# Start-up of the first sequence: how the head-0 projection weights reach SBUF, and when the later layer-norm tiles are loaded, normalised and transposed

A Trainium2 kernel in raw Bass for eight cores, reviewed for correctness before it was run.

## The reference

~~~python
import numpy as np
import jax
import jax.numpy as jnp
def _softmax(x, axis=-1):
    return jax.nn.softmax(x, axis=axis)
def _gelu(x):
    return jax.nn.gelu(x, approximate=True)
def _silu(x):
    return jax.nn.silu(x)
def _sigmoid(x):
    return jax.nn.sigmoid(x)
def _layernorm(x, axis=-1, eps=1e-5):
    m = jnp.mean(x, axis=axis, keepdims=True)
    v = jnp.var(x, axis=axis, keepdims=True)
    return (x - m) / jnp.sqrt(v + eps)
def _scatter_add(tgt, idx, src, axis=0):
    return tgt.at[idx].add(src)
def _segment_sum(src, seg, n):
    return jax.ops.segment_sum(src, seg, n)
kernel_name = 'mk_recurrent_d1_jaxref_1024_1e9bef'
def setup_inputs(seed: int = 0):
    np.random.seed(seed)
    _w = jnp.asarray
    def _L0_attn_setup():
        import jax, jax.numpy as jnp
        import numpy as np
        D_MODEL = 1024
        NUM_HEADS = 4
        KEY_DIM = 1024
        VALUE_DIM = 2048
        HEAD_QK = KEY_DIM // NUM_HEADS
        HEAD_V = VALUE_DIM // NUM_HEADS
        EPS = 1e-05
        CHUNK = 64
        ROPE_BASE = 10000.0
        def apply_rotary(q, k):
            n, d = (q.shape[1], q.shape[-1])
            inv_freq = 1.0 / ROPE_BASE ** (jnp.arange(0, d, 2, dtype=jnp.float32) / d)
            t = jnp.arange(n, dtype=jnp.float32)
            freqs = jnp.outer(t, inv_freq)
            cos = jnp.cos(freqs)[None, :, None, :]
            sin = jnp.sin(freqs)[None, :, None, :]
            def rot(x):
                x1, x2 = jnp.split(x, 2, axis=-1)
                return jnp.concatenate([x1 * cos - x2 * sin, x2 * cos + x1 * sin], axis=-1)
            return (rot(q), rot(k))
        def chunk_retention(q, k, v, gamma, chunk=CHUNK):
            B, H, N, dk = q.shape
            dv = v.shape[-1]
            NC = N // chunk
            qc = jnp.moveaxis(q.reshape(B, H, NC, chunk, dk), 2, 0)
            kc = jnp.moveaxis(k.reshape(B, H, NC, chunk, dk), 2, 0)
            vc = jnp.moveaxis(v.reshape(B, H, NC, chunk, dv), 2, 0)
            idx = jnp.arange(chunk)
            rel = idx[:, None] - idx[None, :]
            D = jnp.where(rel >= 0, gamma[:, None, None] ** rel, 0.0)
            cross_q = (gamma[:, None] ** (idx + 1))[None, :, :, None]
            cross_k = (gamma[:, None] ** (chunk - 1 - idx))[None, :, :, None]
            gC = (gamma ** chunk)[None, :, None, None]
            def step(S, qkv):
                qb, kb, vb = qkv
                attn = jnp.einsum('bhid,bhjd->bhij', qb, kb) * D[None]
                o_intra = jnp.einsum('bhij,bhjd->bhid', attn, vb)
                o_inter = jnp.einsum('bhid,bhde->bhie', qb * cross_q, S)
                S_new = gC * S + jnp.einsum('bhjd,bhje->bhde', kb * cross_k, vb)
                return (S_new, o_intra + o_inter)
            S0 = jnp.zeros((B, H, dk, dv), dtype=q.dtype)
            _, o = jax.lax.scan(step, S0, (qc, kc, vc))
            return jnp.moveaxis(o, 0, 2).reshape(B, H, N, dv)
        def rmsnorm(x, w):
            var = jnp.mean(x * x, axis=-1, keepdims=True)
            return x * jax.lax.rsqrt(var + EPS) * w
        key = jax.random.key(seed)
        ks = jax.random.split(key, 7)
        B, N = (2, 4096)
        s = 0.02
        return {'x': jax.random.normal(ks[0], (B, N, D_MODEL), dtype=jnp.float32), 'Wq': jax.random.normal(ks[1], (D_MODEL, D_MODEL), dtype=jnp.float32) * s, 'Wk': jax.random.normal(ks[2], (D_MODEL, D_MODEL), dtype=jnp.float32) * s, 'Wv': jax.random.normal(ks[3], (D_MODEL, VALUE_DIM), dtype=jnp.float32) * s, 'Wg': jax.random.normal(ks[4], (D_MODEL, VALUE_DIM), dtype=jnp.float32) * s, 'Wo': jax.random.normal(ks[5], (VALUE_DIM, D_MODEL), dtype=jnp.float32) * s, 'gn_weight': jnp.ones((HEAD_V,), dtype=jnp.float32)}
    _L0_attn_in = _L0_attn_setup()
    def _L0_ffn_setup():
        import jax, jax.numpy as jnp
        import numpy as np
        DIM = 1024
        HIDDEN = 3072
        SCALE = 1.0 / 127.0
        def _dequant(w_int, dtype):
            return w_int.astype(dtype) * jnp.asarray(SCALE, dtype)
        key = jax.random.key(seed)
        k_x, k_g, k_u, k_d = jax.random.split(key, 4)
        x = jax.random.normal(k_x, (4, 2048, DIM), dtype=jnp.float32)
        w_gate = jax.random.randint(k_g, (HIDDEN, DIM), -127, 128, dtype=jnp.int32)
        w_up = jax.random.randint(k_u, (HIDDEN, DIM), -127, 128, dtype=jnp.int32)
        w_down = jax.random.randint(k_d, (DIM, HIDDEN), -127, 128, dtype=jnp.int32)
        return {'x': x, 'w_gate': w_gate, 'w_up': w_up, 'w_down': w_down}
    _L0_ffn_in = _L0_ffn_setup()
    _d = {
        "L0_attn_x": _L0_attn_in["x"],
        "L0_attn_Wq": _L0_attn_in["Wq"],
        "L0_attn_Wk": _L0_attn_in["Wk"],
        "L0_attn_Wv": _L0_attn_in["Wv"],
        "L0_attn_Wg": _L0_attn_in["Wg"],
        "L0_attn_Wo": _L0_attn_in["Wo"],
        "L0_attn_gn_weight": _L0_attn_in["gn_weight"],
        "L0_ffn_w_gate": _L0_ffn_in["w_gate"],
        "L0_ffn_w_up": _L0_ffn_in["w_up"],
        "L0_ffn_w_down": _L0_ffn_in["w_down"],
    }
    _x0 = _d["L0_attn_x"]
    _d["L0_attn_x"] = jax.random.normal(jax.random.fold_in(jax.random.key(seed), 1), (16, 2048, 1024), dtype=_x0.dtype)
    del _x0
    return _d
def reference(L0_attn_x, L0_attn_Wq, L0_attn_Wk, L0_attn_Wv, L0_attn_Wg, L0_attn_Wo, L0_attn_gn_weight, L0_ffn_w_gate, L0_ffn_w_up, L0_ffn_w_down):
    def _L0_attn_ref(x, Wq, Wk, Wv, Wg, Wo, gn_weight):
        import jax, jax.numpy as jnp
        import numpy as np
        D_MODEL = 1024
        NUM_HEADS = 4
        KEY_DIM = 1024
        VALUE_DIM = 2048
        HEAD_QK = KEY_DIM // NUM_HEADS
        HEAD_V = VALUE_DIM // NUM_HEADS
        EPS = 1e-05
        CHUNK = 64
        ROPE_BASE = 10000.0
        def apply_rotary(q, k):
            n, d = (q.shape[1], q.shape[-1])
            inv_freq = 1.0 / ROPE_BASE ** (jnp.arange(0, d, 2, dtype=jnp.float32) / d)
            t = jnp.arange(n, dtype=jnp.float32)
            freqs = jnp.outer(t, inv_freq)
            cos = jnp.cos(freqs)[None, :, None, :]
            sin = jnp.sin(freqs)[None, :, None, :]
            def rot(x):
                x1, x2 = jnp.split(x, 2, axis=-1)
                return jnp.concatenate([x1 * cos - x2 * sin, x2 * cos + x1 * sin], axis=-1)
            return (rot(q), rot(k))
        def chunk_retention(q, k, v, gamma, chunk=CHUNK):
            B, H, N, dk = q.shape
            dv = v.shape[-1]
            NC = N // chunk
            qc = jnp.moveaxis(q.reshape(B, H, NC, chunk, dk), 2, 0)
            kc = jnp.moveaxis(k.reshape(B, H, NC, chunk, dk), 2, 0)
            vc = jnp.moveaxis(v.reshape(B, H, NC, chunk, dv), 2, 0)
            idx = jnp.arange(chunk)
            rel = idx[:, None] - idx[None, :]
            D = jnp.where(rel >= 0, gamma[:, None, None] ** rel, 0.0)
            cross_q = (gamma[:, None] ** (idx + 1))[None, :, :, None]
            cross_k = (gamma[:, None] ** (chunk - 1 - idx))[None, :, :, None]
            gC = (gamma ** chunk)[None, :, None, None]
            def step(S, qkv):
                qb, kb, vb = qkv
                attn = jnp.einsum('bhid,bhjd->bhij', qb, kb) * D[None]
                o_intra = jnp.einsum('bhij,bhjd->bhid', attn, vb)
                o_inter = jnp.einsum('bhid,bhde->bhie', qb * cross_q, S)
                S_new = gC * S + jnp.einsum('bhjd,bhje->bhde', kb * cross_k, vb)
                return (S_new, o_intra + o_inter)
            S0 = jnp.zeros((B, H, dk, dv), dtype=q.dtype)
            _, o = jax.lax.scan(step, S0, (qc, kc, vc))
            return jnp.moveaxis(o, 0, 2).reshape(B, H, N, dv)
        def rmsnorm(x, w):
            var = jnp.mean(x * x, axis=-1, keepdims=True)
            return x * jax.lax.rsqrt(var + EPS) * w
        B, N, _ = x.shape
        H = NUM_HEADS
        q1 = (x @ Wq).reshape(B, N, H, HEAD_QK)
        k1 = (x @ Wk).reshape(B, N, H, HEAD_QK)
        q1, k1 = apply_rotary(q1, k1)
        q = jnp.transpose(q1, (0, 2, 1, 3)) * HEAD_QK ** (-0.5)
        k = jnp.transpose(k1, (0, 2, 1, 3))
        v = jnp.transpose((x @ Wv).reshape(B, N, H, HEAD_V), (0, 2, 1, 3))
        gamma = 1.0 - jnp.exp2(-5.0 - jnp.arange(H, dtype=jnp.float32))
        o = chunk_retention(q, k, v, gamma)
        o = jnp.transpose(o, (0, 2, 1, 3))
        o = rmsnorm(o, gn_weight)
        g = jax.nn.silu(x @ Wg)
        o = o.reshape(B, N, VALUE_DIM) * g
        return o @ Wo
    def _L0_ffn_ref(x, w_gate, w_up, w_down):
        import jax, jax.numpy as jnp
        import numpy as np
        DIM = 1024
        HIDDEN = 3072
        SCALE = 1.0 / 127.0
        def _dequant(w_int, dtype):
            return w_int.astype(dtype) * jnp.asarray(SCALE, dtype)
        wg = _dequant(w_gate, x.dtype)
        wu = _dequant(w_up, x.dtype)
        wd = _dequant(w_down, x.dtype)
        gate = jnp.einsum('bsd,hd->bsh', x, wg)
        up = jnp.einsum('bsd,hd->bsh', x, wu)
        h = jax.nn.silu(gate) * up
        return jnp.einsum('bsh,dh->bsd', h, wd)
    x = L0_attn_x
    xn = _layernorm(x, axis=-1)
    s = _L0_attn_ref(xn, L0_attn_Wq, L0_attn_Wk, L0_attn_Wv, L0_attn_Wg, L0_attn_Wo, L0_attn_gn_weight)
    g = _silu(_L0_ffn_ref(xn, L0_ffn_w_gate, L0_ffn_w_up, L0_ffn_w_down))
    x = x + s * g
    return x
~~~

## The kernel before

This version passed the check below.

~~~python
import numpy as np
import ml_dtypes
import concourse.bass as bass
import concourse.mybir as mybir
from concourse.bass_utils import run_bass_kernel_spmd
BF = ml_dtypes.bfloat16
F32 = mybir.dt.float32
BF16 = mybir.dt.bfloat16
I32 = mybir.dt.int32
AF = mybir.ActivationFunctionType
ALU = mybir.AluOpType
NCORE = 8
SEQ = 2
T = 2048
D = 1024
H = 4
DV = 512
KC = D // 128
HID = 3072
HM = HID // 128
NB = 4
NCH = 16
EPS = 1e-5
Q127 = 1.0 / 127.0
SQRT2 = 1.4142135623730951
MAGIC = float(0x5F3759DF)
GAMMAS = [1.0 - 2.0 ** (-5.0 - h) for h in range(H)]
GC = [g ** 128 for g in GAMMAS]
class Sem:
    def __init__(self, nc, name):
        self.h = nc.alloc_semaphore(name)
        self.n = 0
class Lane:
    def __init__(self):
        self.q = []
        self.seen = {}
    def wait(self, *toks):
        for tok in toks:
            if tok is None:
                continue
            sem, v = tok
            if v <= 0 or self.seen.get(sem, 0) >= v:
                continue
            self.seen[sem] = v
            self.q.append((None, sem, v))
    def do(self, fn, sem=None, k=1):
        self.q.append((fn, sem, k))
        if sem is None:
            return None
        sem.n += k
        return (sem, sem.n)
    def replay(self, eng):
        for fn, sem, k in self.q:
            if fn is None:
                eng.wait_ge(sem.h, k)
            else:
                ins = fn(eng)
                if sem is not None:
                    ins.then_inc(sem.h, k)
def _host_consts():
    f = np.arange(128, dtype=np.float64)
    inv_freq = 1.0 / (10000.0 ** (2.0 * f / 256.0))
    ang = np.outer(inv_freq, np.arange(T, dtype=np.float64))
    cosb = np.cos(ang).astype(BF)
    sinb = np.sin(ang).astype(BF)
    j = np.arange(128)
    idm = np.zeros((128, 256), dtype=np.float64)
    idm[:, 0:128] = np.eye(128)
    idm[:, 128:256] = (j[None, :] >= j[:, None])
    sml = np.zeros((128, 8), dtype=np.float64)
    for h in range(H):
        sml[:, h] = GAMMAS[h] ** (127.0 - j)
        c = GAMMAS[h] ** (j + 1.0) / 16.0
        sml[:, 4 + h] = 1024.0 * EPS / (c * c)
    return cosb, sinb, idm.astype(BF), sml.astype(np.float32)
def build_nc():
    nc = bass.Bass("TRN2", target_bir_lowering=False)
    DT = nc.dram_tensor
    x_d = DT("x", [SEQ * T, D], F32, kind="ExternalInput")
    wq_d = DT("wq", [H, 128, 2048], F32, kind="ExternalInput")
    wk_d = DT("wk", [H, 128, 2048], F32, kind="ExternalInput")
    wv_d = DT("wv", [H, 128, 4096], F32, kind="ExternalInput")
    wg_d = DT("wgt", [H, 128, 4096], F32, kind="ExternalInput")
    wo_d = DT("wo", [128, 16 * D], F32, kind="ExternalInput")
    gn_d = DT("gn", [128, 4], F32, kind="ExternalInput")
    fgw_d = DT("fgw", [HM, 128, D], I32, kind="ExternalInput")
    fuw_d = DT("fuw", [HM, 128, D], I32, kind="ExternalInput")
    fdw_d = DT("fdw", [128, HM * D], I32, kind="ExternalInput")
    cos_d = DT("cosb", [128, T], BF16, kind="ExternalInput")
    sin_d = DT("sinb", [128, T], BF16, kind="ExternalInput")
    cst_d = DT("cst", [128, 136], F32, kind="ExternalInput")
    wgu_bf = DT("wgu_bf", [HM, 128, 2048], BF16, kind="Internal")
    og_sp = DT("og_sp", [SEQ * NCH, 128, 2048], BF16, kind="Internal")
    out_d = DT("out", [SEQ * T, D], F32, kind="ExternalOutput")
    base = (nc.sbuf_base + 31) // 32 * 32
    room = (nc.sbuf_usable_end - base) // 32 * 32
    nc.alloc_sbuf_tensor("arena", [128, room // 2], BF16)
    pos = [base]
    def at(name, cols, dt, offset):
        return nc.alloc_sbuf_tensor_at(name, [128, cols], dt, offset=offset)
    def take(nbytes):
        o = pos[0]
        pos[0] += (nbytes + 31) // 32 * 32
        assert pos[0] <= base + room, (pos[0], base + room)
        return o
    def new(name, cols, dt):
        return at(name, cols, dt, take(cols * (4 if dt == F32 else 2)))
    cos_sb = new("cos_sb", T, BF16)
    sin_sb = new("sin_sb", T, BF16)
    cst_sb = new("cst_sb", 136, F32)
    idm_sb = cst_sb[:, 0:128].bitcast(BF16)
    sml_sb = cst_sb[:, 128:136]
    gn_sb = new("gn_sb", 4, F32)
    ss_sb = new("ss_sb", 4, F32)
    st_sb = new("st_sb", 2 * 12, F32)
    mv_sb = new("mv_sb", 2 * 2, F32)
    nl_sb = new("nl_sb", 2 * 4, F32)
    nr_sb = new("nr_sb", 4 * 4, F32)
    xnT = new("xnT", KC * T, BF16)
    o_wo = take(32768)
    wo_sb = at("wo_sb", 16 * D, BF16, o_wo)
    xa = at("xa", 8 * D, F32, o_wo)
    r1 = take(24576)
    wgu = at("wgu", 6 * 2048, BF16, r1)
    r2 = take(49152)
    wd_sb = at("wd_sb", HM * D, BF16, r2)
    WB = []
    for nm, o in (("A", r1), ("B", r2), ("C", r2 + 24576)):
        WB.append((at("wq" + nm, 2048, BF16, o), at("wk" + nm, 2048, BF16, o + 4096),
                   at("wv" + nm, 4096, BF16, o + 8192), at("wg" + nm, 4096, BF16, o + 16384)))
    xn0 = at("xn0", 8 * D, BF16, r2 + 24576)
    wst = at("wst", 6 * 1024, F32, r2)
    r3 = take(24576)
    hT = at("hT", HM * 512, BF16, r3)
    BL = []
    for i in range(2):
        o = r3 + 12288 * i
        BL.append((at(f"qT{i}", 1024, BF16, o), at(f"kT{i}", 1024, BF16, o + 2048),
                   at(f"vt{i}", 2048, BF16, o + 4096), at(f"gg{i}", 2048, BF16, o + 8192)))
    z1 = take(8192)
    ogl = at("ogl", 2 * 2048, BF16, z1)
    Sb = [at("S0", 1024, BF16, z1), at("S1", 1024, BF16, z1 + 2048)]
    eraw = at("eraw", 2 * 1024, BF16, z1 + 4096)
    z2 = take(8192)
    ropeA = at("ropeA", 1024, BF16, z2)
    ropeB = at("ropeB", 1024, BF16, z2 + 2048)
    og = at("og", 4 * 512, BF16, z2 + 4096)
    z3 = take(4096)
    ktok = at("ktok", 2 * 1024, BF16, z3)
    ox = [at("ox0", D, F32, z3), at("ox1", D, F32, z2), at("ox2", D, F32, z2 + 4096)]
    z4 = take(4096)
    g2 = at("g2", D, F32, z4)
    atm = at("atm", 2 * 128, BF16, z4)
    dump = at("dump", 512, BF16, z4 + 512)
    st0 = at("st0", 4 * 12, F32, z4 + 1536)
    mv0 = at("mv0", 4 * 2, F32, z4 + 1536 + 256)
    nl0 = at("nl0", 20, F32, z4 + 1536 + 320)
    sg = new("sg", 3 * 512, BF16)
    xl = new("xl", 2 * D, F32)
    xn = new("xn", 2 * D, BF16)
    ring = [nc.alloc_psum_tensor(f"R{i}", [128, 512], F32) for i in range(4)]
    OA = nc.alloc_psum_tensor("OA", [128, 1024], F32)
    U = nc.alloc_psum_tensor("U", [128, 1024], F32)
    S = {n: Sem(nc, n) for n in (
        "pe act dve poolc const gn wo0 w0 w1 w2 w3 w4 w5 "
        "xl0 xl1 xa0 xa1 xa2 xa3 xa4 xa5 xa6 xa7 ox0 ox1 ox2 st0 st1 st2 "
        "ogs0 ogs1 ogs2 ogs3 kt0 kt1 xt0 xt1 xt2 xt3 ogl0 ogl1 cs0 cs1 cs2 cs3 "
        "wgu0 wgu1 wgu2 wgu3 wgu4 wgu5 wdb wdc pc0 pc1 pc2 pc3 "
        "wqA wkA wvA wgA wqB wkB wvB wgB wqC wkC wvC wgC").split()}
    PE, ACT, DVE, POOL, SP = Lane(), Lane(), Lane(), Lane(), Lane()
    sPE, sACT, sDVE, sPC = S["pe"], S["act"], S["dve"], S["poolc"]
    def dma(lane, sem, out, in_):
        return lane.do(lambda e: e.dma_start(out=out, in_=in_), sem, 16)
    def dma_t(sem, out, in_):
        return SP.do(lambda e: e.dma_start_transpose(out=out, in_=in_), sem, 16)
    ring_free = [None] * 4
    ring_i = [0]
    free = {"U": None, ("O", 0): None, ("O", 1): None}
    g2_free = [None]
    w_tok = {}
    w_use = [None] * 3
    xn_tok = {}
    xl_tok, xl_free = [None] * 2, [None] * 2
    xn_free = [None] * 2
    blk_free = [dict(q=None, k=None, v=None, g=None) for _ in range(2)]
    rope_tok, v_tok, g_tok = {}, {}, {}
    rope_last = [None]
    ox_tok, ox_free = [None] * 3, [None] * 3
    kt_tok, kt_free = {}, [None] * 2
    eraw_free = [None] * 2
    t_const = [None]
    gn_tok = [None]
    def consts():
        t_const[0] = dma(SP, S["const"], cst_sb[:, :], cst_d[:, :])
    def gn_load():
        gn_tok[0] = dma(SP, S["gn"], gn_sb[:, :], gn_d[:, :])
    cs_tok = [None] * NB
    def cs_load(n):
        for o_, i_ in ((cos_sb, cos_d), (sin_sb, sin_d)):
            cs_tok[n] = dma(SP, S[f"cs{n}"], o_[:, n * 512:(n + 1) * 512], i_[:, n * 512:(n + 1) * 512])
        return cs_tok[n]
    def rsqrt16(lane, sem, tok, v, y, a, z):
        lane.wait(tok)
        t = lane.do(lambda e: e.tensor_scalar(out=y.bitcast(I32), in0=v.bitcast(I32), scalar1=-0.5,
                                              scalar2=MAGIC, op0=ALU.mult, op1=ALU.add), sem)
        for p, q, c in ((y, z, -3.0), (z, y, -12.0)):
            lane.wait(t)
            t = lane.do(lambda e, p=p: e.tensor_scalar(out=a, in0=p, scalar1=p, scalar2=v,
                                                       op0=ALU.mult, op1=ALU.mult), sem)
            lane.wait(t)
            t = lane.do(lambda e, p=p, q=q, c=c: e.tensor_scalar(out=q, in0=a, scalar1=c, scalar2=p,
                                                                 op0=ALU.add, op1=ALU.mult), sem)
        return t
    def ln_load(s, t):
        b = t % 2
        SP.wait(xl_free[b])
        row = s * T + t * 128
        xl_tok[b] = dma(SP, S[f"xl{b}"], xl[:, b * D:(b + 1) * D], x_d[row:row + 128, :])
    def ln_norm(s, t):
        b = t % 2
        xs = xl[:, b * D:(b + 1) * D]
        DVE.wait(xl_tok[b])
        DVE.do(lambda e: e.bn_stats(out=st_sb[:, b * 12:b * 12 + 6], in_=xs[:, 0:512]))
        t0 = DVE.do(lambda e: e.bn_stats(out=st_sb[:, b * 12 + 6:b * 12 + 12], in_=xs[:, 512:1024]), sDVE)
        DVE.wait(t0)
        t1 = DVE.do(lambda e: e.bn_aggr(out=mv_sb[:, b * 2:b * 2 + 2], in_=st_sb[:, b * 12:b * 12 + 12]), sDVE)
        DVE.wait(t1)
        v_ = nl_sb[:, b * 4:b * 4 + 1]
        t2 = DVE.do(lambda e: e.tensor_scalar(out=v_, in0=mv_sb[:, b * 2 + 1:b * 2 + 2],
                                              scalar1=256.0, scalar2=256.0 * EPS, op0=ALU.mult, op1=ALU.add), sDVE)
        t2 = rsqrt16(DVE, sDVE, t2, v_, nl_sb[:, b * 4 + 1:b * 4 + 2], nl_sb[:, b * 4 + 2:b * 4 + 3],
                     nl_sb[:, b * 4 + 3:b * 4 + 4])
        DVE.wait(t2, xn_free[b])
        t3 = DVE.do(lambda e: e.tensor_scalar(out=xn[:, b * D:(b + 1) * D], in0=xs,
                                              scalar1=mv_sb[:, b * 2:b * 2 + 1],
                                              scalar2=nl_sb[:, b * 4 + 1:b * 4 + 2],
                                              op0=ALU.subtract, op1=ALU.mult), sDVE)
        xl_free[b] = t3
        return t3
    xa_tok, xa_free = [None] * 8, [None] * 8
    xn0_free = [None] * 8
    def xa_load(t):
        q = t % 8
        SP.wait(xa_free[q])
        xa_tok[q] = dma(SP, S[f"xa{q}"], xa[:, q * D:(q + 1) * D], x_d[t * 128:(t + 1) * 128, :])
        return xa_tok[q]
    st_last = [None] * 4
    def ln0_stats(t):
        c = t % 4
        xs = xa[:, (t % 8) * D:(t % 8 + 1) * D]
        DVE.wait(xa_tok[t % 8], st_last[c])
        DVE.do(lambda e: e.bn_stats(out=st0[:, c * 12:c * 12 + 6], in_=xs[:, 0:512]))
        t0 = DVE.do(lambda e: e.bn_stats(out=st0[:, c * 12 + 6:c * 12 + 12], in_=xs[:, 512:1024]), sDVE)
        DVE.wait(t0)
        st_last[c] = DVE.do(lambda e: e.bn_aggr(out=mv0[:, c * 2:c * 2 + 2],
                                                in_=st0[:, c * 12:c * 12 + 12]), sDVE)
    def ln0_chain(c0, m):
        v, y, z, a, nb = (nl0[:, o + c0:o + c0 + m] for o in (0, 4, 8, 12, 16))
        mv = mv0[:, 2 * c0:2 * (c0 + m)].rearrange("p (t w) -> p w t", w=2)
        DVE.wait(st_last[c0 + m - 1])
        t = DVE.do(lambda e: e.tensor_scalar(out=v, in0=mv[:, 1, :], scalar1=256.0, scalar2=256.0 * EPS,
                                             op0=ALU.mult, op1=ALU.add), sDVE)
        DVE.wait(t)
        t = DVE.do(lambda e: e.tensor_scalar(out=y.bitcast(I32), in0=v.bitcast(I32), scalar1=-0.5,
                                             scalar2=MAGIC, op0=ALU.mult, op1=ALU.add), sDVE)
        for p, q, k in ((y, z, -3.0), (z, y, -12.0)):
            DVE.wait(t)
            t = DVE.do(lambda e, p=p: e.tensor_mul(out=a, in0=p, in1=p), sDVE)
            DVE.wait(t)
            t = DVE.do(lambda e: e.tensor_mul(out=a, in0=a, in1=v), sDVE)
            DVE.wait(t)
            t = DVE.do(lambda e, p=p, q=q, k=k: e.scalar_tensor_tensor(out=q, in0=a, scalar=k, in1=p,
                                                                       op0=ALU.add, op1=ALU.mult), sDVE)
        DVE.wait(t)
        return DVE.do(lambda e: e.scalar_tensor_tensor(out=nb, in0=mv[:, 0, :], scalar=-1.0, in1=y,
                                                       op0=ALU.mult, op1=ALU.mult), sDVE)
    def ln0_apply(t, t_chain, act):
        c, b = t % 4, t % 8
        xs = xa[:, b * D:(b + 1) * D]
        dst = xn0[:, b * D:(b + 1) * D]
        if not act:
            DVE.wait(t_chain, xn0_free[b])
            tok = DVE.do(lambda e: e.tensor_scalar(out=dst, in0=xs, scalar1=mv0[:, c * 2:c * 2 + 1],
                                                   scalar2=nl0[:, 4 + c:5 + c],
                                                   op0=ALU.subtract, op1=ALU.mult), sDVE)
        else:
            ACT.wait(t_chain, xn0_free[b])
            tok = ACT.do(lambda e: e.activation(out=dst, in_=xs, func=AF.Identity, scale=nl0[:, 4 + c:5 + c],
                                                bias=nl0[:, 16 + c:17 + c]), sACT)
        xa_free[b] = tok
        st_last[c] = tok
        return tok
    def xnT_tile(t):
        return xnT[:, :].rearrange("p (k t) -> p k t", k=KC)[:, :, t * 128:(t + 1) * 128]
    def ln_trans_pe(t, t_norm):
        r = ring_i[0] % 4
        ring_i[0] += 1
        X = ring[r][:, :].bitcast(BF16)
        PE.wait(t_const[0], t_norm, ring_free[r])
        def tr(e):
            for k in range(KC):
                ins = e.transpose(X[:, k * 128:(k + 1) * 128],
                                  xn0[:, t * D + k * 128:t * D + (k + 1) * 128], idm_sb[:, 0:128])
            return ins
        t_pe = PE.do(tr, sPE)
        xn0_free[t % 8] = t_pe
        ACT.wait(t_pe)
        ring_free[r] = ACT.do(lambda e: e.copy(out=xnT_tile(t), in_=X.rearrange("p (k t) -> p k t", k=KC)), sACT)
        xn_tok[(0, t)] = ring_free[r]
    def ln0_trans(t, t_norm):
        b = t % 8
        SP.wait(t_norm)
        xn_tok[(0, t)] = xn0_free[b] = dma_t(S[f"xt{t % 4}"], xnT_tile(t), xn0[:, b * D:(b + 1) * D])
    def ln_trans(s, t, t_norm, t_room):
        b = t % 2
        SP.wait(t_norm, t_room)
        xn_tok[(s, t)] = xn_free[b] = dma_t(S[f"xt{t % 4}"], xnT_tile(t), xn[:, b * D:(b + 1) * D])
    def group(mm, *toks, parts=((0, None),)):
        r = ring_i[0] % 4
        ring_i[0] += 1
        PE.wait(ring_free[r], *toks)
        def go(e, k0, k1):
            for k in range(k0, k1):
                l, m = mm(k)
                ins = e.matmul(ring[r][:, :], l, m, start=(k == 0), stop=(k == KC - 1))
            return ins
        for n, (k0, t_w) in enumerate(parts):
            k1 = parts[n + 1][0] if n + 1 < len(parts) else KC
            PE.wait(t_w)
            tok = PE.do(lambda e, k0=k0, k1=k1: go(e, k0, k1), sPE if k1 == KC else None)
        return r, tok
    def g_qk(s, bi, which, d):
        h, n = bi // 4, bi % 4
        wi = (0, 1, 2, 1)[h]
        w = WB[wi][which]
        r, tok = group(lambda k: (w[:, k * 256 + d * 128:k * 256 + (d + 1) * 128],
                                  xnT[:, k * T + n * 512:k * T + (n + 1) * 512]),
                       *(xn_tok[(s, 4 * n + u)] for u in range(4)), parts=w_tok[(s, h, which)])
        e0 = which * 1024 + d * 512
        ACT.wait(tok, eraw_free[which])
        t_ev = ACT.do(lambda e: e.copy(out=eraw[:, e0:e0 + 512], in_=ring[r][:, :]), sACT)
        ring_free[r] = t_ev
        if d == 1:
            rope(s, bi, which, t_ev)
    def rope(s, bi, which, t_ev):
        n, sl = bi % 4, bi % 2
        er = eraw[:, which * 1024:(which + 1) * 1024].rearrange("p (d t) -> p d t", d=2)
        c_ = cos_sb[:, n * 512:(n + 1) * 512].unsqueeze(1).to_broadcast([128, 2, 512])
        s_ = sin_sb[:, n * 512:(n + 1) * 512].unsqueeze(1).to_broadcast([128, 2, 512])
        A3 = ropeA[:, :].rearrange("p (d t) -> p d t", d=2)
        B3 = ropeB[:, :].rearrange("p (d t) -> p d t", d=2)
        dst = BL[sl][which]
        DVE.wait(cs_tok[n], t_ev, rope_last[0])
        DVE.do(lambda e: e.tensor_mul(out=A3, in0=er, in1=c_))
        t1 = DVE.do(lambda e: e.tensor_mul(out=B3, in0=er, in1=s_), sDVE)
        eraw_free[which] = t1
        DVE.wait(t1, blk_free[sl]["q" if which == 0 else "k"])
        DVE.do(lambda e: e.tensor_sub(out=dst[:, 0:512], in0=ropeA[:, 0:512], in1=ropeB[:, 512:1024]))
        rope_tok[(s, bi, which)] = DVE.do(
            lambda e: e.tensor_add(out=dst[:, 512:1024], in0=ropeA[:, 512:1024], in1=ropeB[:, 0:512]), sDVE)
        rope_last[0] = rope_tok[(s, bi, which)]
        if which == 1:
            SP.wait(rope_last[0], kt_free[sl], ox_free[0])
            kt_tok[(s, bi)] = dma_t(S[f"kt{sl}"], ktok[:, sl * 1024:(sl + 1) * 1024].rearrange("p (c t) -> p c t", c=8),
                                    dst[:, :])
    def g_vg(s, bi, which, cc):
        h, n, sl = bi // 4, bi % 4, bi % 2
        wi = (0, 1, 2, 1)[h]
        w = WB[wi][which]
        t0 = n * 512 + cc * 128
        r, tok = group(lambda k: (xnT[:, k * T + t0:k * T + t0 + 128], w[:, k * 512:(k + 1) * 512]),
                       xn_tok[(s, 4 * n + cc)], parts=w_tok[(s, h, which)])
        dst = BL[sl][which][:, cc * 512:(cc + 1) * 512]
        if which == 2:
            ACT.wait(t_const[0], tok, blk_free[sl]["v"])
            t_ev = ACT.do(lambda e: e.activation(out=dst, in_=ring[r][:, :], func=AF.Identity,
                                                 scale=sml_sb[:, h:h + 1]), sACT)
            v_tok[(s, bi, cc)] = t_ev
        else:
            ACT.wait(tok, blk_free[sl]["g"])
            t_ev = ACT.do(lambda e: e.activation(out=dst, in_=ring[r][:, :], func=AF.Silu), sACT)
            g_tok[(s, bi, cc)] = t_ev
        ring_free[r] = t_ev
        if which == 3 and cc == 3:
            w_use[wi] = tok
    def proj(s, bi, g):
        if g < 4:
            g_qk(s, bi, g // 2, g % 2)
        else:
            g_vg(s, bi, 2 if g < 8 else 3, g % 4)
    class Ret:
        def __init__(self, s):
            self.s = s
            self.m, self.u, self.o, self.st, self.sq, self.og, self.r = ({} for _ in range(7))
            self.store = [None] * 4
            self.og_room = ox_free[2]
        def where(self, i):
            h, c = i // 16, i % 16
            bi = h * 4 + c // 4
            return h, c, bi, c % 4, bi % 2
        def scores(self, i):
            h, c, bi, cc, sl = self.where(i)
            qT, kT = BL[sl][0], BL[sl][1]
            r = ring_i[0] % 4
            ring_i[0] += 1
            PE.wait(rope_tok[(self.s, bi, 0)], rope_tok[(self.s, bi, 1)], ring_free[r])
            def sc(e):
                for d in range(2):
                    o = d * 512 + cc * 128
                    ins = e.matmul(ring[r][:, 0:128], kT[:, o:o + 128], qT[:, o:o + 128],
                                   start=(d == 0), stop=(d == 1))
                return ins
            t_at = PE.do(sc, sPE)
            DVE.wait(t_const[0], t_at, self.o.get(i - 2), g2_free[0])
            a = (i % 2) * 128
            self.m[i] = DVE.do(lambda e: e.scalar_tensor_tensor(
                out=atm[:, a:a + 128], in0=ring[r][:, 0:128], scalar=float(1.0 / GC[h]),
                in1=idm_sb[:, 128:256], op0=ALU.mult, op1=ALU.mult), sDVE)
            ring_free[r] = self.m[i]
        def upd(self, i):
            h, c, bi, cc, sl = self.where(i)
            if c == 15:
                return
            vt = BL[sl][2]
            b = sl * 1024 + cc * 128
            PE.wait(kt_tok[(self.s, bi)], v_tok[(self.s, bi, cc)], free["U"])
            def um(e):
                for d in range(2):
                    ins = e.matmul(U[:, d * 512:(d + 1) * 512], ktok[:, b + d * 512:b + d * 512 + 128],
                                   vt[:, cc * 512:(cc + 1) * 512], start=True, stop=True)
                return ins
            self.u[i] = PE.do(um, sPE)
            if cc == 3 or c == 14:
                kt_free[sl] = self.u[i]
            DVE.wait(self.u[i], self.o.get(i - 1))
            dst, src = Sb[(c + 1) % 2], Sb[c % 2]
            if c == 0:
                self.st[i + 1] = DVE.do(lambda e: e.tensor_copy(out=dst[:, :], in_=U[:, :]), sDVE)
            else:
                DVE.wait(self.st[i])
                self.st[i + 1] = DVE.do(lambda e: e.scalar_tensor_tensor(
                    out=dst[:, :], in0=src[:, :], scalar=float(GC[h]), in1=U[:, :],
                    op0=ALU.mult, op1=ALU.add), sDVE)
            free["U"] = self.st[i + 1]
        def out(self, i):
            h, c, bi, cc, sl = self.where(i)
            qT, vt = BL[sl][0], BL[sl][2]
            a = (i % 2) * 128
            ob = (i % 2) * 512
            PE.wait(self.m[i], v_tok[(self.s, bi, cc)], free["O", i % 2])
            if c > 0:
                PE.wait(self.st[i])
            def om(e):
                ins = e.matmul(OA[:, ob:ob + 512], atm[:, a:a + 128], vt[:, cc * 512:(cc + 1) * 512],
                               start=True, stop=(c == 0))
                if c > 0:
                    for d in range(2):
                        o = d * 512 + cc * 128
                        ins = e.matmul(OA[:, ob:ob + 512], qT[:, o:o + 128],
                                       Sb[c % 2][:, d * 512:(d + 1) * 512], start=False, stop=(d == 1))
                return ins
            self.o[i] = PE.do(om, sPE)
            ACT.wait(self.o[i], self.og.get(i - 4), self.sq.get(i - 1), g2_free[0])
            self.sq[i] = ACT.do(lambda e: e.activation(
                out=dump[:, :], in_=OA[:, ob:ob + 512], func=AF.Square, scale=SQRT2,
                accum_out=ss_sb[:, i % 4:i % 4 + 1]), sACT)
            q = i % 4
            POOL.wait(t_const[0], self.sq[i], self.og.get(i - 4))
            v_ = nr_sb[:, 4 * q:4 * q + 1]
            t = POOL.do(lambda e: e.tensor_scalar(
                out=v_, in0=ss_sb[:, q:q + 1], scalar1=sml_sb[:, 4 + h:5 + h], scalar2=None,
                op0=ALU.add), sPC)
            self.r[i] = rsqrt16(POOL, sPC, t, v_, nr_sb[:, 4 * q + 1:4 * q + 2],
                                nr_sb[:, 4 * q + 2:4 * q + 3], nr_sb[:, 4 * q + 3:4 * q + 4])
            if cc == 3:
                for w in "qkv":
                    blk_free[sl][w] = self.o[i]
            for f in paced.get((self.s, i), ()):
                f()
        def gate(self, i):
            h, c, bi, cc, sl = self.where(i)
            gg = BL[sl][3]
            q = i % 4
            DVE.wait(self.r[i], g_tok[(self.s, bi, cc)], self.store[i % 4], self.og_room)
            b, ob = (i % 4) * 512, (i % 2) * 512
            self.og[i] = DVE.do(lambda e: e.scalar_tensor_tensor(
                out=og[:, b:b + 512], in0=OA[:, ob:ob + 512], scalar=nr_sb[:, 4 * q + 1:4 * q + 2],
                in1=gg[:, cc * 512:(cc + 1) * 512], op0=ALU.mult, op1=ALU.mult), sDVE)
            free["O", i % 2] = self.og[i]
            if cc == 3:
                blk_free[sl]["g"] = self.og[i]
            SP.wait(self.og[i])
            self.store[i % 4] = dma(SP, S[f"ogs{i % 4}"], og_sp[self.s * NCH + c, :, h * 512:(h + 1) * 512],
                                    og[:, b:b + 512])
        def slot(self, j):
            i, part = j // 3, j % 3
            if part == 0:
                if 0 <= i < 64:
                    self.upd(i)
            elif part == 1:
                if 0 <= i + 1 < 64:
                    self.scores(i + 1)
                if 0 <= i - 1 < 64:
                    self.gate(i - 1)
            else:
                if 0 <= i < 64:
                    self.out(i)
    w_src = ((wq_d, "wq"), (wk_d, "wk"), (wv_d, "wv"), (wg_d, "wg"))
    def w_load(s, h, which, j):
        wi = (0, 1, 2, 1)[h]
        src, p = w_src[which]
        POOL.wait(w_use[wi])
        if (s, h) == (0, 2):
            POOL.wait(*xn0_free)
        w_tok[(s, h, which)] = [(0, dma(POOL, S[p + "ABC"[wi]], WB[wi][which][:, j * 1024:(j + 1) * 1024],
                                        src[h, :, j * 1024:(j + 1) * 1024]))]
    wst_free = [None] * 6
    n_wst = [0]
    def w_first(which, *js):
        for j in js:
            q = n_wst[0] % 6
            n_wst[0] += 1
            src = w_src[which][0]
            st = wst[:, q * 1024:(q + 1) * 1024]
            SP.wait(wst_free[q])
            t_ld = dma(SP, S[f"w{q}"], st, src[0, :, j * 1024:(j + 1) * 1024])
            POOL.wait(t_ld)
            wst_free[q] = POOL.do(lambda e, st=st, j=j: e.tensor_copy(
                out=WB[0][which][:, j * 1024:(j + 1) * 1024], in_=st), sPC)
            w_tok.setdefault((0, 0, which), []).append((j * (2 if which > 1 else 4), wst_free[q]))
            w_use[1] = wst_free[q]
    def w_pieces(s, h):
        return [(s, h, w, j) for w in range(4) for j in range(4 if w > 1 else 2)]
    pc_tok = [None] * 4
    def precast(m, up):
        q = m // 6
        pc_tok[q] = dma(POOL, S[f"pc{q}"], wgu_bf[m, :, up * 1024:(up + 1) * 1024], (fgw_d, fuw_d)[up][m, :, :])
    wo_tok = [None]
    def wo_load(k):
        POOL.wait(*xa_free)
        wo_tok[0] = dma(POOL, S["wo0"], wo_sb[:, k * D:(k + 1) * D], wo_d[:, k * D:(k + 1) * D])
    def wo_scale():
        POOL.wait(wo_tok[0], gn_tok[0])
        for k in range(16):
            wo_tok[0] = POOL.do(lambda e, k=k: e.tensor_scalar(
                out=wo_sb[:, k * D:(k + 1) * D], in0=wo_sb[:, k * D:(k + 1) * D],
                scalar1=gn_sb[:, k % 4:k % 4 + 1], scalar2=2.0, op0=ALU.mult, op1=ALU.mult), sPC)
    def wd_load(m):
        up = m // 12
        POOL.wait(w_use[1 + up])
        wd_tok[up] = dma(POOL, S["wdc" if up else "wdb"], wd_sb[:, m * D:(m + 1) * D], fdw_d[:, m * D:(m + 1) * D])
    paced = {}
    def pace(s, first, last, fns):
        for n, f in enumerate(fns):
            paced.setdefault((s, first + n * (last - first + 1) // len(fns)), []).append(f)
    for s_ in range(SEQ):
        for h_, first, last in ((1, 2, 11), (2, 18, 27), (3, 30, 37)):
            pace(s_, first, last, [lambda a=a: w_load(*a) for a in w_pieces(s_, h_)])
        pace(s_, 46, 61, [lambda m=m: wd_load(m) for m in range(12, 24)])
    pieces = [lambda m=m, up=up: precast(m, up) for m in range(HM) for up in range(2)]
    pace(0, 12, 17, pieces[0:12])
    pace(0, 20, 27, pieces[12:20])
    pace(0, 28, 31, pieces[20:26])
    pace(0, 32, 37, pieces[26:32])
    pace(0, 38, 45, [lambda k=k: wo_load(k) for k in range(16)])
    pace(0, 46, 61, pieces[32:48])
    wgu_tok = [None] * 6
    wgu_free = [None] * 6
    wd_tok = {}
    h_tok = {}
    sg_free = [None] * 3
    f_last = [None]
    n_wgu = [0]
    def wgu_load(m):
        q = n_wgu[0] % 6
        n_wgu[0] += 1
        SP.wait(wgu_free[q], pc_tok[m // 6])
        wgu_tok[q] = dma(SP, S[f"wgu{q}"], wgu[:, q * 2048:(q + 1) * 2048], wgu_bf[m, :, :])
    def gate_up(s, b, m, up):
        q = m % 6
        w0 = q * 2048 + up * 1024
        r, tok = group(lambda k: (wgu[:, w0 + k * 128:w0 + (k + 1) * 128],
                                  xnT[:, k * T + b * 512:k * T + (b + 1) * 512]),
                       wgu_tok[q])
        g0 = (m % 3) * 512
        if not up:
            ACT.wait(tok, sg_free[m % 3])
            t_ev = ACT.do(lambda e: e.activation(out=sg[:, g0:g0 + 512], in_=ring[r][:, :],
                                                 func=AF.Silu, scale=Q127), sACT)
            ring_free[r] = t_ev
            h_tok["g", m] = t_ev
        else:
            wgu_free[q] = tok
            DVE.wait(tok, h_tok["g", m], f_last[0])
            if b == 0:
                DVE.wait(*(blk_free[m // 12][w] for w in "qkvg"))
            t_ev = DVE.do(lambda e: e.tensor_mul(out=hT[:, m * 512:(m + 1) * 512], in0=sg[:, g0:g0 + 512],
                                                 in1=ring[r][:, :]), sDVE)
            ring_free[r] = t_ev
            sg_free[m % 3] = t_ev
            h_tok[m] = t_ev
        return tok
    ogl_tok, ogl_free = [None] * 2, [None] * 2
    def ogl_load(s, t, ret):
        q = t % 2
        SP.wait(ogl_free[q], *ret.store)
        ogl_tok[q] = dma_t(S[f"ogl{q}"], ogl[:, q * 2048:(q + 1) * 2048].rearrange("p (c t) -> p c t", c=16),
                           og_sp[s * NCH + t, :, :])
    def ox_load(s, t):
        q = t % 3
        row = s * T + t * 128
        SP.wait(ox_free[q])
        ox_tok[q] = dma(SP, S[f"ox{q}"], ox[q][:, :], x_d[row:row + 128, :])
    def tile_out(s, b, tt):
        t = b * 4 + tt
        PE.wait(free["U"], wd_tok[0], wd_tok[1])
        n_last = [None]
        def fm(e, k):
            for n in range(2):
                ins = e.matmul(U[:, n * 512:(n + 1) * 512],
                               hT[:, k * 512 + tt * 128:k * 512 + (tt + 1) * 128],
                               wd_sb[:, k * D + n * 512:k * D + (n + 1) * 512],
                               start=(k == 0), stop=(k == HM - 1))
            return ins
        for k in range(HM):
            PE.wait(h_tok[k])
            n_last[0] = PE.do(lambda e, k=k: fm(e, k), sPE if k == HM - 1 else None)
        t_f = n_last[0]
        f_last[0] = t_f
        ACT.wait(t_f, g2_free[0])
        t_g = ACT.do(lambda e: e.activation(out=g2[:, :], in_=U[:, :], func=AF.Silu,
                                            scale=Q127 * Q127), sACT)
        free["U"] = t_g
        PE.wait(ogl_tok[t % 2], wo_tok[0], free["O", 0], free["O", 1])
        pieces = [(0, 1024, OA[:, :])]
        if s == SEQ - 1 and t == NCH - 1:
            PE.wait(*ring_free)
            pieces = [(0, 512, OA[:, 0:512]), (512, 256, OA[:, 512:768]), (768, 256, ring[0][:, 0:256])]
        for c0, w, bank in pieces:
            c1 = c0 + w
            def sm(e, c0=c0, w=w, bank=bank):
                for k in range(16):
                    for c in range(0, w, 512):
                        n = min(512, w - c)
                        ins = e.matmul(bank[:, c:c + n],
                                       ogl[:, (t % 2) * 2048 + k * 128:(t % 2) * 2048 + (k + 1) * 128],
                                       wo_sb[:, k * D + c0 + c:k * D + c0 + c + n], start=(k == 0), stop=(k == 15))
                return ins
            t_s = PE.do(sm, sPE)
            ogl_free[t % 2] = t_s
            DVE.wait(t_s, t_g)
            t_m = DVE.do(lambda e, c0=c0, c1=c1, bank=bank: e.tensor_mul(out=g2[:, c0:c1], in0=g2[:, c0:c1],
                                                                         in1=bank), sDVE)
            free["O", 0] = free["O", 1] = t_m
            DVE.wait(t_m, ox_tok[t % 3])
            t_a = DVE.do(lambda e, c0=c0, c1=c1: e.tensor_add(out=ox[t % 3][:, c0:c1], in0=ox[t % 3][:, c0:c1],
                                                              in1=g2[:, c0:c1]), sDVE)
            g2_free[0] = t_a
            SP.wait(t_a)
            row = s * T + t * 128
            ox_free[t % 3] = dma(SP, S[f"st{t % 3}"], out_d[row:row + 128, c0:c1], ox[t % 3][:, c0:c1])
        return t_f, t_s
    t_dump = DVE.do(lambda e: e.memset(dump[:, :], 0.0), sDVE)
    def warm(n):
        PE.wait(t_dump)
        for _ in range(n):
            PE.do(lambda e: e.matmul(ring[3][:, 0:256], dump[:, 0:128], dump[:, 0:256], start=True, stop=True))
    def order(s):
        qk, v, g = (0, 1, 2, 3), (4, 5, 6, 7), (8, 9, 10, 11)
        if s:
            return [(bi, x) for bi in range(16) for x in qk + v + g]
        first = [(0, v), (0, qk[:2]), (1, v[:2]), (0, qk[2:]), (1, v[2:]), (0, g), (1, qk), (1, g)]
        for bi in (2, 3):
            first += [(bi, v[:2]), (bi, qk), (bi, v[2:]), (bi, g)]
        first += [(bi, qk + v + g) for bi in range(4, 16)]
        return [(bi, x) for bi, xs in first for x in xs]
    ln_tok = {}
    def ln0_pair(t):
        ln0_stats(t)
        ln0_stats(t + 1)
        ln_tok["c"] = ln0_chain(t % 4, 2)
    def apply0(t, act):
        ln_tok[t] = ln0_apply(t, ln_tok["c"], act)
    def x_load(*ts):
        for t in ts:
            xa_load(t)
    x_load(0, 1)
    consts()
    x_load(2, 3)
    w_first(2, 0, 1, 2, 3)
    x_load(4, 5)
    w_first(0, 0, 1)
    cs_load(0)
    x_load(6, 7)
    w_first(1, 0, 1)
    w_first(3, 0, 1, 2, 3)
    ACT.wait(t_dump)
    ACT.do(lambda e: e.activation(out=sg[:, 0:128], in_=dump[:, 0:128], func=AF.Silu))
    warm(90)
    ln0_pair(0)
    apply0(0, False)
    apply0(1, True)
    ln_trans_pe(0, ln_tok[0])
    ln_trans_pe(1, ln_tok[1])
    ln0_pair(2)
    apply0(2, False)
    apply0(3, True)
    x_load(8, 9)
    cs_load(1)
    def ln0_step(p):
        if p < 2:
            ln_trans_pe(p + 2, ln_tok[p + 2])
        if p == 3:
            ln0_pair(4)
            apply0(4, False)
            apply0(5, True)
        elif p in (4, 5):
            ln_trans_pe(p, ln_tok[p])
            if p == 4:
                ln0_pair(6)
                apply0(6, False)
        elif p == 7:
            apply0(7, True)
        elif p in (8, 9):
            ln_trans_pe(p - 2, ln_tok[p - 2])
            if p == 9:
                x_load(10, 11)
        elif p == 11:
            x_load(12, 13)
            cs_load(2)
            x_load(14, 15)
            cs_load(3)
            gn_load()
        elif p in (14, 19, 26, 31):
            t = {14: 8, 19: 10, 26: 12, 31: 14}[p]
            ln0_pair(t)
            for u in (t, t + 1):
                apply0(u, True)
                ln0_trans(u, ln_tok[u])
    late = {15: (-2,), 16: (0,), 17: (1,), 18: (2, 3), 19: (4, 5), 20: (6, 7), 21: (8,), 22: (9, 10), 23: (11,)}
    for s in range(SEQ):
        ret = Ret(s)
        for p, (bi, g) in enumerate(order(s)):
            for j in late.get(p, ()) if s == 0 and p < 24 else (p - 12,):
                ret.slot(j)
            proj(s, bi, g)
            if s == 0:
                ln0_step(p)
            bi = p // 12
            if p % 12 < 11:
                continue
            if bi >= 10:
                if bi == 10:
                    for q in range(6):
                        wgu_free[q] = w_use[0]
                    n_wgu[0] = 0
                wgu_load(bi - 10)
        for b in range(NB):
            for m in range(HM):
                for up in range(2):
                    if b == 0:
                        ret.slot(180 + 2 * m + up)
                    gu_last = gate_up(s, b, m, up)
                if m + 6 < HM:
                    wgu_load(m + 6)
                if b == 0 and 1 <= m < 13:
                    POOL.wait(h_tok["g", m])
                    wd_load(m - 1)
                if s == 0 and b == 0 and m == 13:
                    wo_scale()
                if m == 18:
                    if b == 0:
                        ogl_free[0] = ogl_free[1] = ret.o[63]
                        SP.wait(rope_tok[(s, 15, 0)], rope_tok[(s, 15, 1)], *ret.store)
                    ogl_load(s, 4 * b, ret)
                    ogl_load(s, 4 * b + 1, ret)
                    ox_load(s, 4 * b)
                    if s + 1 < SEQ:
                        if b == 0:
                            ln_load(s + 1, 0)
                            ln_load(s + 1, 1)
            if b < NB - 1:
                for m in range(6):
                    wgu_load(m)
            elif s + 1 < SEQ:
                w_use[0] = wgu_free[5]
                for a_ in w_pieces(s + 1, 0):
                    w_load(*a_)
            for tt in range(4):
                t = 4 * b + tt
                if tt < 3:
                    ox_load(s, t + 1)
                t_f, t_s = tile_out(s, b, tt)
                if tt < 2:
                    ogl_load(s, t + 2, ret)
                if s + 1 < SEQ:
                    ln_trans(s + 1, t, ln_norm(s + 1, t), gu_last)
                    if t + 2 < NCH:
                        ln_load(s + 1, t + 2)
        if s + 1 < SEQ:
            for i in range(2):
                blk_free[i] = dict(q=f_last[0], k=f_last[0], v=f_last[0], g=f_last[0])
            eraw_free[0] = eraw_free[1] = t_s
            w_use[1] = w_use[2] = f_last[0]
            DVE.wait(ox_free[1])
    SP.wait(*ox_free)
    with nc.Block() as blk:
        @blk.sync
        def _(e):
            SP.replay(e)
        @blk.tensor
        def _(e):
            PE.replay(e)
        @blk.scalar
        def _(e):
            ACT.replay(e)
        @blk.vector
        def _(e):
            DVE.replay(e)
        @blk.gpsimd
        def _(e):
            POOL.replay(e)
    return nc
_NC_CACHE = None
def kernel(L0_attn_x, L0_attn_Wq, L0_attn_Wk, L0_attn_Wv, L0_attn_Wg,
           L0_attn_Wo, L0_attn_gn_weight, L0_ffn_w_gate, L0_ffn_w_up,
           L0_ffn_w_down):
    global _NC_CACHE
    f32 = lambda a: np.asarray(a, dtype=np.float32)
    i32 = lambda a: np.asarray(a, dtype=np.int32)
    C = np.ascontiguousarray
    x = f32(L0_attn_x)
    def heads(w, n):
        return C(f32(w).reshape(KC, 128, H, n).transpose(2, 1, 0, 3).reshape(H, 128, KC * n))
    wq, wk = heads(L0_attn_Wq, 256), heads(L0_attn_Wk, 256)
    wv, wg = heads(L0_attn_Wv, 512), heads(L0_attn_Wg, 512)
    wo = C(f32(L0_attn_Wo).reshape(16, 128, D).transpose(1, 0, 2).reshape(128, 16 * D))
    gn = C(f32(L0_attn_gn_weight).reshape(4, 128).T)
    def ffn(w):
        return C(i32(w).reshape(HM, 128, KC, 128).transpose(0, 3, 2, 1).reshape(HM, 128, D))
    fgw, fuw = ffn(L0_ffn_w_gate), ffn(L0_ffn_w_up)
    fdw = C(i32(L0_ffn_w_down).T.reshape(HM, 128, D).transpose(1, 0, 2).reshape(128, HM * D))
    cosb, sinb, idm, sml = _host_consts()
    cst = np.concatenate([idm.view(np.float32), sml], axis=1)
    if _NC_CACHE is None:
        _NC_CACHE = build_nc()
    nc = _NC_CACHE
    in_maps = []
    for c in range(NCORE):
        in_maps.append({
            "x": C(x[c * SEQ:(c + 1) * SEQ].reshape(SEQ * T, D)),
            "wq": wq, "wk": wk, "wv": wv, "wgt": wg, "wo": wo, "gn": gn,
            "fgw": fgw, "fuw": fuw, "fdw": fdw,
            "cosb": cosb, "sinb": sinb, "cst": cst,
        })
    res = run_bass_kernel_spmd(nc, in_maps, core_ids=list(range(NCORE)))
    outs = [r["out"].reshape(SEQ, T, D) for r in res.results]
    return np.concatenate(outs, axis=0)
~~~

## The change

The head-0 q, k, v and gate weights are now cast from fp32 to bf16 by the GpSimd DMA straight into their final buffers, so the fp32 staging area and the Pool copies go away. Each of the twelve pieces has its own semaphore. A few waits on the Sync and Pool lanes put the first x tiles, the weights and the remaining x tiles on the wire in the order of need. The statistics, chain and apply steps of layer-norm tiles 8 to 15 are spread over more projection steps so that they do not come in bursts, and those of tiles 8 to 11 finish earlier.

~~~diff
--- before.py
+++ after.py
@@ -128,9 +128,8 @@
     for nm, o in (("A", r1), ("B", r2), ("C", r2 + 24576)):
         WB.append((at("wq" + nm, 2048, BF16, o), at("wk" + nm, 2048, BF16, o + 4096),
                    at("wv" + nm, 4096, BF16, o + 8192), at("wg" + nm, 4096, BF16, o + 16384)))
     xn0 = at("xn0", 8 * D, BF16, r2 + 24576)
-    wst = at("wst", 6 * 1024, F32, r2)
     r3 = take(24576)
     hT = at("hT", HM * 512, BF16, r3)
     BL = []
     for i in range(2):
@@ -161,9 +160,9 @@
     ring = [nc.alloc_psum_tensor(f"R{i}", [128, 512], F32) for i in range(4)]
     OA = nc.alloc_psum_tensor("OA", [128, 1024], F32)
     U = nc.alloc_psum_tensor("U", [128, 1024], F32)
     S = {n: Sem(nc, n) for n in (
-        "pe act dve poolc const gn wo0 w0 w1 w2 w3 w4 w5 "
+        "pe act dve poolc const gn wo0 w0 w1 w2 w3 w4 w5 w6 w7 w8 w9 w10 w11 "
         "xl0 xl1 xa0 xa1 xa2 xa3 xa4 xa5 xa6 xa7 ox0 ox1 ox2 st0 st1 st2 "
         "ogs0 ogs1 ogs2 ogs3 kt0 kt1 xt0 xt1 xt2 xt3 ogl0 ogl1 cs0 cs1 cs2 cs3 "
         "wgu0 wgu1 wgu2 wgu3 wgu4 wgu5 wdb wdc pc0 pc1 pc2 pc3 "
         "wqA wkA wvA wgA wqB wkB wvB wgB wqC wkC wvC wgC").split()}
@@ -513,23 +512,16 @@
         if (s, h) == (0, 2):
             POOL.wait(*xn0_free)
         w_tok[(s, h, which)] = [(0, dma(POOL, S[p + "ABC"[wi]], WB[wi][which][:, j * 1024:(j + 1) * 1024],
                                         src[h, :, j * 1024:(j + 1) * 1024]))]
-    wst_free = [None] * 6
-    n_wst = [0]
+    landed = {}
     def w_first(which, *js):
         for j in js:
-            q = n_wst[0] % 6
-            n_wst[0] += 1
             src = w_src[which][0]
-            st = wst[:, q * 1024:(q + 1) * 1024]
-            SP.wait(wst_free[q])
-            t_ld = dma(SP, S[f"w{q}"], st, src[0, :, j * 1024:(j + 1) * 1024])
-            POOL.wait(t_ld)
-            wst_free[q] = POOL.do(lambda e, st=st, j=j: e.tensor_copy(
-                out=WB[0][which][:, j * 1024:(j + 1) * 1024], in_=st), sPC)
-            w_tok.setdefault((0, 0, which), []).append((j * (2 if which > 1 else 4), wst_free[q]))
-            w_use[1] = wst_free[q]
+            q = (0, 2, 4, 8)[which] + j
+            landed[which, j] = dma(POOL, S[f"w{q}"], WB[0][which][:, j * 1024:(j + 1) * 1024],
+                                   src[0, :, j * 1024:(j + 1) * 1024])
+            w_tok.setdefault((0, 0, which), []).append((j * (2 if which > 1 else 4), landed[which, j]))
     def w_pieces(s, h):
         return [(s, h, w, j) for w in range(4) for j in range(4 if w > 1 else 2)]
     pc_tok = [None] * 4
     def precast(m, up):
@@ -680,19 +672,24 @@
         ln0_stats(t + 1)
         ln_tok["c"] = ln0_chain(t % 4, 2)
     def apply0(t, act):
         ln_tok[t] = ln0_apply(t, ln_tok["c"], act)
+    def norm_late(t):
+        apply0(t, True)
+        ln0_trans(t, ln_tok[t])
     def x_load(*ts):
         for t in ts:
             xa_load(t)
     x_load(0, 1)
     consts()
     x_load(2, 3)
+    POOL.wait(xa_tok[1])
     w_first(2, 0, 1, 2, 3)
+    SP.wait(landed[2, 1])
     x_load(4, 5)
-    w_first(0, 0, 1)
     cs_load(0)
     x_load(6, 7)
+    w_first(0, 0, 1)
     w_first(1, 0, 1)
     w_first(3, 0, 1, 2, 3)
     ACT.wait(t_dump)
     ACT.do(lambda e: e.activation(out=sg[:, 0:128], in_=dump[:, 0:128], func=AF.Silu))
@@ -704,9 +701,10 @@
     ln_trans_pe(1, ln_tok[1])
     ln0_pair(2)
     apply0(2, False)
     apply0(3, True)
-    x_load(8, 9)
+    SP.wait(landed[1, 1])
+    x_load(8, 9, 10, 11)
     cs_load(1)
     def ln0_step(p):
         if p < 2:
             ln_trans_pe(p + 2, ln_tok[p + 2])
@@ -722,22 +720,25 @@
         elif p == 7:
             apply0(7, True)
         elif p in (8, 9):
             ln_trans_pe(p - 2, ln_tok[p - 2])
-            if p == 9:
-                x_load(10, 11)
         elif p == 11:
             x_load(12, 13)
             cs_load(2)
             x_load(14, 15)
             cs_load(3)
             gn_load()
-        elif p in (14, 19, 26, 31):
-            t = {14: 8, 19: 10, 26: 12, 31: 14}[p]
-            ln0_pair(t)
-            for u in (t, t + 1):
-                apply0(u, True)
-                ln0_trans(u, ln_tok[u])
+        if p in (13, 15):
+            norm_late(p - 5)
+            norm_late(p - 4)
+        if p in (11, 13):
+            ln0_pair(p - 3)
+        elif p in (24, 25, 30, 31):
+            ln0_stats({24: 12, 25: 13, 30: 14, 31: 15}[p])
+        elif p in (26, 32):
+            ln_tok["c"] = ln0_chain(2 if p == 32 else 0, 2)
+        elif p in (28, 29, 33, 34):
+            norm_late({28: 12, 29: 13, 33: 14, 34: 15}[p])
     late = {15: (-2,), 16: (0,), 17: (1,), 18: (2, 3), 19: (4, 5), 20: (6, 7), 21: (8,), 22: (9, 10), 23: (11,)}
     for s in range(SEQ):
         ret = Ret(s)
         for p, (bi, g) in enumerate(order(s)):
~~~

## The check

The check is the build for the chip, then a run in the instruction-level simulator with its race detector on. The run must end, and the outputs must be finite and agree with the reference within bounds. The ways it can end:

A. it passes
B. a data race: two accesses to the same memory (SBUF, PSUM or DRAM) that nothing orders, a PSUM bank conflict among them
C. a semaphore race: a wait that different increments can meet, or an increment or clear that is not ordered with a wait and can change what the wait sees
D. deadlock or hang: instructions wait on each other for ever, whether the build finds the cycle, the simulator stops, or the run times out
E. NaN or inf turns up in an output or on the way
F. wrong values: finite, but they differ from the reference by more than the check allows
G. a read of memory that was never written or still holds another tile's data, or an access out of bounds
H. the build refuses the kernel: no space, an operand or instruction that the hardware rules do not allow, or a check of the builder such as low-precision accumulation
I. the chip stops the program with an error

## The review, before the run

**Weights into `WB[0]`.** `w_first` writes r1 with a casting DMA from the Pool queue. The Trainium skill's DMA page allows casts only from GpSimd, and `w_load` already uses this form.
- `q = (0, 2, 4, 8)[which] + j` gives 0–1, 2–3, 4–7 and 8–11. That is twelve semaphores with one increment of 16 each, and w0 to w11 are all declared.
- The split points are right. wv and wg hold 512 columns per k, so a piece covers two k (`j * 2`). wq and wk hold 256, so a piece covers four. `group` waits on each piece before its first k.
- The next writer of r1 is `wgu_load`, behind `wgu_free[q] = w_use[0]`, a PE token taken after all pieces were waited for.

**Region r2 without `wst`.** `w_use[1]` is now None when `w_load(0, 1, …)` runs, so the Pool does not wait. Nothing else has touched r2 to r2+24576 by then, because `xn0` starts at r2+24576. By the head-3 loads (p=104 on), head 1's `g_vg` calls (p up to 95) have set `w_use[1]`. `wd_load` comes later still. Safe.

**New waits and deadlock.** Every wait names a token already emitted, and each lane replays in emission order, so emission order is itself a valid schedule. SP issues xa0 to xa3, then waits w5. The Pool waits only xa1 before issuing w4 to w7, then the remaining pieces without waits. SP's later wait on w3 depends on nothing behind it in SP.

**Semaphore xa1.** The Pool waits for 16 and tile 9 later raises it to 32. The x_load of tile 9 follows `SP.wait(landed[1, 1])`, a DMA the Pool issues after its xa1 wait. The second increment is therefore ordered behind the wait.

**xa slots.** `x_load(8, 9, 10, 11)` needs slots 0–3 released. `apply0` of tiles 0–3 is emitted before it, so `xa_free` holds the right tokens. Tiles 12–15 load at p=11, after applies 4, 5 (p=3), 6 (p=4) and 7 (p=7).

**Statistics slots and `ln_tok["c"]`.** Reuse is by t%4.
- Pair 8 runs at p=11. At p=13 `norm_late(8)` and `norm_late(9)` are emitted before `ln0_pair(10)` replaces the chain token. Tiles 10 and 11 apply at p=15.
- Stats 12 and 13 run at p=24 and 25, their chain at 26, and the applies at 28 and 29. Stats 14 and 15 run at 30 and 31, their chain at 32, and the applies at 33 and 34. No chain token is replaced before its last user.
- Each `ln0_stats` waits `st_last[c]`, the previous apply in that slot, so `mv0` and `nl0` are not overwritten under ACT. The split chain waits the second tile's `bn_aggr`, and the in-order DVE count covers the first.

**`xn_tok` before use.** Block 2 needs tile 8 at p=24 and tiles 8–11 at p=26; they are set at p=13 and 15. Block 3 needs tile 12 at p=36, tile 13 at p=37 and all four at p=38; they are set at 28, 29, 33 and 34. Block 1 is unchanged.

**Semaphores xt0 to xt3, the place that deserves the least trust.** Tiles 8 and 12 share xt0. The transpose of tile 12 waits its ACT apply at p=28. That apply follows ACT's evacuation of p=26, whose matmuls waited tiles 8–11. The 16 is therefore consumed by PE before the second DMA can start. The same holds for tiles 13 to 15.

**`xn0` slots.** Tiles 8–15 wait the PE transposes of tiles 0–7. `w_load(0, 2)` at p=68 or later sees the final `xn0_free`, and `wo_load` at p=128 or later sees the final `xa_free`.

**SWDGE load.** Twelve casting DMAs in a row also occur for head 0 of the second sequence, which passed.

**Numerics.** The first-head weights now go through the same DMA cast as the other heads. The layer-norm arithmetic is unchanged.

Chances: A 93%, B 2%, C 2%, D 1%, E 0.3%, F 0.5%, G 0.5%, H 0.5%, I 0.2%.

Forecast: A

## The result

The version passed the check. It also gave the right result on a Trainium2 chip.

## Which parts matter

Each of these was run through the same check:

- the change without its part at lines 690 to 695 (from `w_first(2, 0, 1, 2, 3)`) of the kernel before: passed the check
- the change without its part at lines 708 to 708 (from `x_load(8, 9)`) of the kernel before: gave wrong values ("output 0 (16, 2048, 1024): relative error 3.849e-01 (under 2e-2 is asked for); farthest at (0, 1544, 395): -13720.2998046875 for 21111.75390625")

## Why

**Every tile still has exactly one load.** The change deletes `x_load(10, 11)` from step p == 9 and widens the early call to `x_load(8, 9, 10, 11)`. The second run with a part left out shows that the two edits belong together. With the old `x_load(8, 9)` and the p == 9 call gone, tiles 10 and 11 have no load at all.

In that variant `xa_tok[2]` and `xa_tok[3]` still hold the tokens of tiles 2 and 3, which are long met. `ln0_stats(10)` then reads slot 2, which still holds tile 2's x. All of that memory is written and ordered, so the result is finite and wrong: relative error 3.849e-01.

The farthest point, token 1544, lies in tile 12 (1536 to 1663), whose own x is right. The likely path is the retention state `Sb`, which carries the wrong chunks 10 and 11 forward. The left-out part also held `SP.wait(landed[1, 1])`. Dropping that wait alone was not run, but the missing load is enough to explain the values.

**The early load overwrites nothing live.** `xa_load` waits `xa_free[q]`, which is read when the code is emitted. `apply0` of tiles 0 to 3 stands above the call, so the four tokens are real. Were the call moved above `apply0(2, False)`, slots 2 and 3 would have `None`, `Lane.wait` would skip it, and the DMA could overwrite x still being read (not run).

**The weight pieces are counted apart.** `q = (0, 2, 4, 8)[which] + j` gives twelve distinct semaphores, each raised once by 16, and `group` waits each piece before its first k. The Trainium skill, on DMA: Bandwidth & Descriptors, says that two DMAs in flight on one semaphore can satisfy a wait for the first too early. One shared semaphore per matrix with these piecewise waits would be exposed to that (not run).

**Region r2.** With `wst` gone nothing writes r2 to r2+24576 before `w_load(0, 1, …)`, so an unset `w_use[1]` is harmless there. `xn0` lies above, and `w_load` for head 2 still waits `*xn0_free`.

**The two lanes do not block each other.** SP issues xa0 to xa3 and then stands at `SP.wait(landed[2, 1])`. Pool stands first at `POOL.wait(xa_tok[1])`, whose DMA SP has already issued, and then issues w4 to w7. SP's later wait on w3 is for a Pool DMA with no further wait before it.

The first run with a part left out drops the xa1 and w5 waits and the reordering, and it passes. The two waits are therefore not needed to pass this check and appear to serve only the order of traffic; moving `w_first(0, 0, 1)` changes neither lane's own order, since `w_first` now puts work on the Pool lane and `x_load` and `cs_load` on the SP lane.

**The xa1 wait and its second increment.** Pool waits for 16 on a semaphore that tile 9 raises to 32. SP issues tile 9 only after `SP.wait(landed[2, 1])`, a DMA that Pool issues after its xa1 wait. That alone orders the two, and `landed[1, 1]` does so again.

**Layer-norm pairs.** Each `norm_late` follows the chain of its own pair: 8 and 9 at p = 13 after the chain at 11, 10 and 11 at 15 after 13, 12 and 13 at 28 and 29 after 26, 14 and 15 at 33 and 34 after 32. Moving one of these ACT applies ahead of its chain would leave it waiting on an older token and free to read stale `nl0` (not run). `ln0_stats` waits `st_last[c]`, which guards reuse of the slot.

**The transposes arrive in time.** Block 3 first uses tile 12 at p = 36, and its transpose is emitted at p = 28. The second use of xt0 to xt3 follows an ACT apply queued behind evacuations whose matmuls had waited for the first use.

The runs do not settle whether the new order is faster, nor which of the remaining waits could go.

## On a chip

A simulator pass leaves open how the twelve queued casting DMAs behave on the real Pool queue: the Trainium skill's Debugging Trainium Hangs page names too many descriptors for the SBUF carveout as a cause of hangs. The run on the Trainium2 chip gave the right result, so that did not happen there. Nothing shown gives the speed.

## The review in hindsight

The forecast was right. The deciding step was following each tile from load to statistics, apply, transpose and first use by p, with the emission order of tokens; the claim "`apply0` of tiles 0–3 is emitted before it" covers the slots on which the change depends.

Three points are thinner than they look. The review checked that the slots for tiles 10 and 11 were free, but did not say that the p == 9 load had been deleted and that this call is now their only one; the second left-out run shows that this is where the values hang.

For xa1 it credited `SP.wait(landed[1, 1])`, while the earlier `SP.wait(landed[2, 1])` already gives the order.

Finally, "No chain token is replaced before its last user" is true but guards the harmless direction. The next pair's chain works in the other two slots, so waiting on its later DVE token would cost time and not values. The danger is an apply emitted before its own chain.

## What to carry to other kernels

When a load schedule is moved, list every tile index and count its loads: a reused slot whose load was lost still holds an old tile and an already met token, so the result can be finite and wrong with no race. Where wait tokens are read at emission time, check that the token named belongs to the current trip, since an unset or older one is accepted silently. Where pieces of one matrix are waited for separately while in flight together, give each its own semaphore. Leaving parts out one at a time can show which lines carry data, but a pass without a wait does not prove the wait needless; work out from the code what else orders the accesses.
